# A change to a kernel

A Trainium2 kernel in raw Bass. Each change is traced through the code before it is run; then its result is given, and at the end why.

## The inputs

From the reference program:

~~~python
kernel_name = 'mk_vit_tower_d2_tok_img768_r4_dcd939'
~~~

The reference program's inputs, by name, type and shape:

~~~text
x: float32 [8, 3, 128, 128]
L0_tok_W: float32 [192, 768]
L0_tok_b: float32 [192]
L0_attn_w_inp: float32 [1, 192, 576]
L0_attn_b_inp: float32 [576]
L0_attn_w_out: float32 [1, 192, 192]
L0_attn_b_out: float32 [192]
L0_attn_omega: float32 [16, 16]
L0_ffn_Wg: float32 [192, 4]
L0_ffn_bg: float32 [4]
L0_ffn_Wge: float32 [4, 192, 8]
L0_ffn_bge: float32 [4, 8]
L0_ffn_W1: float32 [32, 192, 768]
L0_ffn_b1: float32 [32, 768]
L0_ffn_W2: float32 [32, 768, 192]
L0_ffn_b2: float32 [32, 192]
L1_attn_Wq: float32 [192, 192]
L1_attn_bq: float32 [192]
L1_attn_Wk: float32 [192, 192]
L1_attn_bk: float32 [192]
L1_attn_Wv: float32 [192, 192]
L1_attn_bv: float32 [192]
L1_attn_Wo: float32 [192, 192]
L1_attn_bo: float32 [192]
L1_ffn_gate_weight: float32 [8, 192]
L1_ffn_gate_bias: float32 [8]
L1_ffn_w1: float32 [8, 128, 192]
L1_ffn_w2: float32 [8, 192, 128]
L1_ffn_w3: float32 [8, 128, 192]
L1_ffn_sw1: float32 [128, 192]
L1_ffn_sw2: float32 [192, 128]
L1_ffn_sw3: float32 [128, 192]
~~~

## The kernel

This version passes the check below. Parts that the changes do not touch are left out, as marked.

~~~python
import math
from contextlib import ExitStack, nullcontext
import numpy as np
import concourse.bass as bass
from concourse import mybir
F32 = mybir.dt.float32
I32 = mybir.dt.int32
U32 = mybir.dt.uint32
F16 = mybir.dt.float16
ALU = mybir.AluOpType
ACT = mybir.ActivationFunctionType
X = mybir.AxisListType.X
P = 128
NIMG, NCH, IMG, PATCH = 8, 3, 128, 16
SIDE = IMG // PATCH
SEQ = SIDE * SIDE
TOK = NIMG * SEQ
NT = TOK // P
IPT = P // SEQ
D = 192
DA, DB = P, D - P
PD = NCH * PATCH * PATCH
KP = PD // P
H, HD = 12, 16
HPAD = 32
HG = P // HPAD
HB = H // HG
NPAIR = H // 2
VW = HD + 1
LN_EPS = 1e-5
RFM_EPS = 1e-6
G, EG = 4, 8
NE = G * EG
HID = 768
KH = HID // P
PICKS = 4
NOV = (TOK * PICKS) // P - 1
XW = D + DB
RING = 4
STEPS = 8
ROUNDS = NE // STEPS
OV_ROUNDS = -(-NOV // STEPS)
OVPAD = (OV_ROUNDS + 1) * STEPS
IDS_AHEAD = 4
HOT_AHEAD = 5
E1, INTER = 8, 128
N1 = E1 + 1
BIG = 1.0e30
BANK = 512
CONST = {}
_at = 0
for _name, _w in (("ident", P), ("causal", SEQ), ("future", SEQ), ("rope_cos", D), ("rope_sin", D),
                  ("before", P), ("earlier", EG), ("place", P),
                  ("ones", P), ("index", NOV), ("row", 1), ("token", NT), ("y_row", NT), ("no_row", 2), ("ov_first", OVPAD), ("ln_eps", 1), ("rfm_eps", 1)):
    CONST[_name] = (_at, _at + _w)
    _at += _w
NCONST = _at
def shape_constants():
    c = np.zeros((P, NCONST), np.float32)
    def put(name, a):
        c[:, CONST[name][0]:CONST[name][1]] = a
    row = np.arange(P)
    pos = row % SEQ
    put("ident", np.eye(P))
    put("causal", np.arange(SEQ)[None, :] >= pos[:, None])
    put("future", -BIG * (np.arange(SEQ)[None, :] > pos[:, None]))
    half = D // 2
    freq = (1.0 / (np.float32(10000.0) ** (np.arange(half, dtype=np.float32) * np.float32(2.0) / np.float32(D)))).astype(np.float32)
    ang = pos.astype(np.float32)[:, None] * freq[None, :]
    put("rope_cos", np.repeat(np.cos(ang), 2, axis=1))
    put("rope_sin", np.stack([-np.sin(ang), np.sin(ang)], axis=2).reshape(P, D))
    put("before", row[:, None] < row[None, :])
    put("earlier", EG - np.arange(EG)[None, :])
    put("place", 1 + np.arange(P)[None, :])
    put("ones", 1.0)
    put("index", np.arange(NOV)[None, :])
    put("row", row[:, None])
    put("token", row[:, None] + P * np.arange(NT)[None, :] - TOK)
    put("y_row", row[:, None] + P * np.arange(NT)[None, :] - PICKS * TOK)
    put("no_row", np.array([TOK, PICKS * TOK])[None, :])
    put("ov_first", P * np.arange(OVPAD)[None, :])
    put("ln_eps", LN_EPS)
    put("rfm_eps", RFM_EPS)
    return c
def columns(w, twice=False):
    out = np.zeros((P, 2, w.shape[1]), np.float32)
    out[:, 0], out[0:DB, 1] = w[0:DA], w[DA:D]
    if twice:
        out[DB:P, 1] = w[DA:D]
    return out
def rows_of(v):
    return np.broadcast_to(v[None, :], (P, v.shape[0]))
def by_parity(v):
    return np.repeat(v.reshape(NPAIR, 2, HD).transpose(1, 0, 2).reshape(2, D // 2), SEQ, axis=0)
def packed(*parts):
    return np.ascontiguousarray(np.concatenate([np.asarray(a, np.float32).reshape(a.shape[0], -1) for a in parts], axis=1))
def laid_out(i):
    a = {}
    x = i["x"].reshape(NIMG, NCH, SIDE, PATCH, SIDE, PATCH).transpose(1, 3, 5, 0, 2, 4).reshape(KP, P, NT, P)
    a["patches"] = packed(x.transpose(1, 2, 0, 3))
    a["tok_w"] = packed(i["L0_tok_W"].T.reshape(KP, P, D).transpose(1, 0, 2))
    omega = np.zeros((P // HD, HD, P // HD, HD), np.float32)
    for n in range(P // HD):
        omega[n, :, n, :] = i["L0_attn_omega"].T
    a["attn0_rows"] = packed(rows_of(i["L0_tok_b"]), omega.reshape(P, P), rows_of(i["L0_attn_b_out"]))
    w, b = i["L0_attn_w_inp"][0], i["L0_attn_b_inp"]
    with_b = np.concatenate([w, b[None, :]])
    wv = columns(w[:, 2 * D:])
    wv[DB, 1] = b[2 * D:]
    a["attn0_w"] = packed(with_b[:, 0:2 * D].T.reshape(3, P, D + 1).transpose(1, 0, 2), wv, columns(i["L0_attn_w_out"][0]))
    a["attn1_in"] = packed(columns(np.concatenate([i["L1_attn_Wq"], i["L1_attn_Wk"], i["L1_attn_Wv"]], axis=1), True), columns(i["L1_attn_Wo"]),
                           rows_of(i["L1_attn_bq"]), rows_of(i["L1_attn_bk"]), by_parity(i["L1_attn_bv"]), rows_of(i["L1_attn_bo"]))
    b1T = np.zeros((P, KH, NE + OVPAD), np.float32)
    b1T[:, :, 0:NE] = i["L0_ffn_b1"].reshape(NE, KH, P).transpose(2, 1, 0)
    wge = i["L0_ffn_Wge"].transpose(1, 0, 2).reshape(D, NE)
    a["route_in"] = packed(columns(np.concatenate([i["L0_ffn_Wg"], wge], axis=1), True), rows_of(i["L0_ffn_bg"]), rows_of(i["L0_ffn_bge"].reshape(NE)), b1T,
                           columns(i["L1_ffn_gate_weight"].T, True), rows_of(i["L1_ffn_gate_bias"]))
    a["expert_rows"] = packed(i["L0_ffn_b1"], i["L0_ffn_b2"])
    w1 = i["L0_ffn_W1"]
    w1_tail = w1[:, DA:D].reshape(NE, DB, 2, HID // 2).transpose(0, 2, 1, 3).reshape(NE, P, HID // 2)
    w2 = i["L0_ffn_W2"].reshape(NE, KH, P, D).transpose(0, 2, 1, 3).reshape(NE, P, KH * D)
    a["experts"] = np.ascontiguousarray(np.concatenate([w1[:, 0:DA], w1_tail, w2], axis=2))
    w1, w3, w2 = (np.concatenate([i["L1_ffn_s" + n][None], i["L1_ffn_" + n]]) for n in ("w1", "w3", "w2"))
    w13 = np.stack([w1, w3], axis=1).transpose(3, 0, 1, 2)
# ... lines 125 to 127 left out
def vit_tower(nc, dram, consts, out, dbg=None):
    es = ExitStack()
    with es:
        def sb(name, shape, dt=F32):
            return es.enter_context(nc.sbuf_tensor(name, shape, dt))
        def sem(name):
            return es.enter_context(nc.semaphore(name))
        xn_rows = nc.dram_tensor("xn_rows", (TOK, XW), F32).ap()
        y_picks = nc.dram_tensor("y_picks", (PICKS * TOK, D), F32).ap()
        cst = sb("cst", [P, NCONST])
        def const(name, rows=P, cols=None):
            a, b = CONST[name]
            return cst[0:rows, a:(b if cols is None else a + cols)]
# ... lines 141 to 145 left out
        def views(tile, *shapes):
            out, at = [], 0
            for shape in shapes:
                n = math.prod(shape)
                v = tile[:, at:at + n]
                out.append(v.rearrange("p (a b) -> p a b", a=shape[0]) if len(shape) == 2 else v)
                at += n
            return out
# ... lines 154 to 188 left out
        work_g, work_e = sb("work_g", [P, NT, G]), sb("work_e", [P, NT * G, EG])
# ... lines 190 to 197 left out
        comb = sb("comb", [P, NT, NE])
        combT = sb("combT", [NE, TOK])
# ... lines 200 to 211 left out
        pick_g, pick_e = sb("pick_g", [P, 2, NT, G]), sb("pick_e", [P, 2, NT, NE])
# ... lines 213 to 223 left out
        y_back = qk_padT[:, :, :, :].rearrange("p t j n -> p t (j n)").rearrange("p t (k d) -> p t k d", k=PICKS)
# ... lines 225 to 231 left out
        ps = es.enter_context(nc.psum_tensor("ps", [P, 8, BANK], F32))
# ... lines 233 to 251 left out
        pool_may = sem("pool_may")
        gates_centred, gates_exp, comb_ready = sem("gates_centred"), sem("gates_exp"), sem("comb_ready")
        extra_col_ready, extra_at_mm, ov_onehot_ready, ov_mm, tile_info_ready = (
            sem("extra_col_ready"), sem("extra_at_mm"), sem("ov_onehot_ready"), sem("ov_mm"), sem("tile_info_ready"))
        b1T_sb = sem("b1T_sb")
        combT_mm, combT_sb, b2_mm, b2_added = sem("combT_mm"), sem("combT_sb"), sem("b2_mm"), sem("b2_added")
        w_dma, x_dma, y_dma = ([sem(f"{n}{u}") for u in range(RING)] for n in ("w_dma", "x_dma", "y_dma"))
        rowsT_mm, rowsT_sb, up_mm, gelu_done, down_mm, y_ready = (
            sem("rowsT_mm"), sem("rowsT_sb"), sem("up_mm"), sem("gelu_done"), sem("down_mm"), sem("y_ready"))
        y_back_dma = [sem(f"y_back_dma{t}") for t in range(NT)]
        ffn_dma = sem("ffn_dma")
        qk_biased, rope_cos_part = sem("qk_biased"), sem("rope_cos_part")
# ... lines 264 to 266 left out
        out_dma = sem("out_dma")
        ident = const("ident")
        def number_of_ov_tiles(engine):
            engine.wait_ge(tile_info_ready, TILE_INFO)
            return engine.value_load(ov_tiles[0:1, 0:1], min_val=0, max_val=NOV)
        def where_tile(engine, tiles, ov_round, step):
            if ov_round is None or (isinstance(ov_round, int) and ov_round * STEPS + step < 0):
                return nullcontext()
            return engine.If(tiles > ov_round * STEPS + step)
        def is_overflow(ov_round, step):
            return ov_round is not None and not (isinstance(ov_round, int) and ov_round * STEPS + step < 0)
        def expert_of(engine, i, ov_round, step):
            if not is_overflow(ov_round, step):
                return i * STEPS + step
            return engine.value_load(tile_expert[0:1, bass.ds(ov_round * STEPS + step, 1)], min_val=0, max_val=NE - 1)
        def rounds(engine, body):
            body(0, None, True, None)
            with engine.Fori(1, ROUNDS - 1) as i:
                body(i, None, False, None)
            tiles = number_of_ov_tiles(engine)
            body(ROUNDS - 1, -1, False, tiles)
            with engine.Fori(0, OV_ROUNDS) as r:
                with engine.If(tiles > r * STEPS):
                    body(r + ROUNDS, r, False, tiles)
                engine.nop()
            return tiles
        block = es.enter_context(nc.Block())
        @block.sync
        def _(sp):
            for t in range(NT):
                sp.dma_start(patchesT[:, t].rearrange("p k n -> p (k n)"), dram["patches"][:, t * KP * P:(t + 1) * KP * P]).then_inc(x_in_dma[t], 16)
            sp.dma_start(attn0_rows[:, :], dram["attn0_rows"]).then_inc(attn0_rows_dma, 16)
            sp.dma_start(attn0_w[:, :], dram["attn0_w"]).then_inc(attn0_dma, 16)
            sp.dma_start(attn1_in[:, :], dram["attn1_in"]).then_inc(attn1_dma, 16)
            sp.dma_start(route_in[:, :], dram["route_in"]).then_inc(route_dma, 16)
            sp.dma_start(expert_rows[:, :], dram["expert_rows"]).then_inc(route_dma, 16)
            def load_expert(e, u, done):
                sp.dma_start(expert_w[:, u, :], dram["experts"][bass.ds(e, 1), :, :].rearrange("a p n -> (a p) n")).then_inc(done, 16)
            for u in range(RING):
                load_expert(u, u, w_dma[u])
            sp.dma_start(ffn1[:, :], dram["ffn1_in"]).then_inc(ffn_dma, 16)
            sp.wait_ge(xn_ready, 2 * NT)
            sp.dma_start(xn_rows.rearrange("(t p) d -> p t d", p=P), xn[:, :, :]).then_inc(xn_dma, 16)
            def feed(i, ov_round, first, tiles):
                for u in range(STEPS):
                    with where_tile(sp, tiles, ov_round, u):
                        with where_tile(sp, tiles, ov_round, u + RING):
                            sp.wait_ge(down_mm, i * STEPS + u + 1)
                            load_expert(expert_of(sp, i, ov_round, u + RING), u % RING, w_dma[u % RING])
            tiles = rounds(sp, feed)
            for u in range(RING):
                sp.wait_ge(y_dma[u], 16 * ((tiles + (NE + RING - 1 - u)) // RING))
            y_tok = y_picks[0:PICKS * TOK, :].rearrange("(k t p) d -> t p k d", k=PICKS, p=P)
            for t in range(NT):
                sp.dma_start(y_back[:, t], y_tok[t]).then_inc(y_back_dma[t], 16)
            sp.wait_ge(summed, N1)
            sp.dma_start(out.rearrange("(t i) s d -> (i s) t d", t=NT), h[:, :, :]).then_inc(out_dma, 16)
            sp.wait_ge(out_dma, 16)
        @block.gpsimd
        def _(pool):
            pool.memset(qk_pad[:, :, :, HD:HPAD], 0.0).then_inc(pads_zeroed, 1)
            pool.memset(v_bd[:, :, :, :], 0.0).then_inc(pads_zeroed, 1)
            pool.memset(att[:, :, D:XW], 0.0).then_inc(pads_zeroed, 1)
            pool.memset(xn[:, :, D + 1:XW], 0.0).then_inc(pads_zeroed, 1)
            pool.memset(xn[:, :, D:D + 1], 1.0).then_inc(pads_zeroed, 1)
            pool.wait_ge(pads_zeroed, 5)
            for par in range(2):
                pool.memset(v_bd[par * SEQ:(par + 1) * SEQ, :, :, par * VW + HD:par * VW + HD + 1], 1.0).then_inc(pads_zeroed, 1)
            pool.wait_ge(pads_zeroed, PADS)
            pool.wait_ge(const_dma, 16)
            pool.memset(x_rows[:, :, :], 0.0).then_inc(rows_zeroed, 1)
            pool.tensor_copy(place16[:, :], const("place")).then_inc(tables_ready, 1)
            pool.tensor_copy(row_codes[:, :, :, 0], const("token").unsqueeze(2).to_broadcast([P, NT, NE])).then_inc(tables_ready, 1)
            pool.wait_ge(attn0_rows_dma, 16)
            for a in range(2):
                if a == 1:
# ... lines 343 to 349 left out
                if a == 0:
                    def gather(i, u, first=False):
                        tile, x_u = i * STEPS + u, u % RING
                        pool.wait_ge(ids_sb, tile + 1)
                        if not (first and u < RING):
                            pool.wait_ge(rowsT_mm, tile - RING + 1)
                        pool.sem_inc(pool_may, 1)
                        pool.indirect_dma_start(out=x_rows[:, x_u, :], out_offset=None, in_=xn_rows,
                                                in_offset=bass.IndirectOffsetOnAxis(ap=row_ids[:, u % STEPS, 0:1], axis=0),
                                                bounds_check=TOK - 1, oob_is_err=False).then_inc(x_dma[x_u], 16)
                    def send(i, ov_round, first, tiles):
                        for u in range(STEPS):
                            with where_tile(pool, tiles, ov_round, u):
                                with where_tile(pool, tiles, ov_round, u + IDS_AHEAD):
                                    gather(i, u + IDS_AHEAD)
                                pool.wait_ge(y_ready, i * STEPS + u + 1)
                                pool.sem_inc(pool_may, 1)
                                pool.indirect_dma_start(out=y_picks, out_offset=bass.IndirectOffsetOnAxis(ap=row_ids[:, u, 1:2], axis=0),
                                                        in_=y_rows[:, u % RING, :], in_offset=None,
                                                        bounds_check=PICKS * TOK - 1, oob_is_err=False).then_inc(y_dma[u % RING], 16)
                    pool.wait_ge(rows_zeroed, 1)
                    pool.wait_ge(xn_dma, 16)
# ... lines 372 to 374 left out
                else:
                    for t in range(NT):
                        pool.wait_ge(qk_biased, t + 1)
                        pool.tensor_tensor(fexp[:, t].rearrange("p h f -> p (h f)").rearrange("p (m n) -> p m n", m=2),
                                           turned[:, t].rearrange("p (m n) -> p m n", m=2),
                                           const("rope_cos").unsqueeze(1).to_broadcast([P, 2, D]), ALU.mult).then_inc(rope_cos_part, 1)
        @block.scalar
        def _(act):
# ... lines 383 to 385 left out
            def turned_tokens(r):
                act.wait_ge(moments, (r + 1) * NT)
                act.activation(rstd[:, :, 0], mv[:, :, 1], ACT.Sqrt, bias=const("ln_eps")).then_inc(deviation, 1)
                for t in range(NT):
                    act.wait_ge(xnT_mm, r * NT + t + 1)
                    act.copy(xnT[:, :, t * P:(t + 1) * P], ps[:, TOKENS_BANK[r > 0][t], 0:2 * P].rearrange("p (c n) -> p c n", c=2)).then_inc(xnT_sb, 1)
            act.wait_ge(w_feat_mm, 1)
            for c, rows in ((0, slice(0, P)), (1, slice(0, DB + 1))):
                w = ps[rows, 4 + c, 0:3 * (P + P // HD)].rearrange("p (b n) -> p b n", b=3)
                act.copy(w_feat[rows, c, 0:2 * D].rearrange("p (b n) -> p b n", b=3), w[:, :, 0:P]).then_inc(w_feat_sb, 1)
                act.copy(w_feat[rows, c, 2 * D:].rearrange("p (b n) -> p b n", b=3), w[:, :, P:]).then_inc(w_feat_sb, 1)
            turned_tokens(0)
            def features(t):
                act.wait_ge(feat_centred, t + 1)
                act.activation(qk_pad[:, t, :, 0:HD], turned[:, t].rearrange("p (h f) -> p h f", f=HD), ACT.Exp).then_inc(qk_pad_ready, 1)
            def features_turned(t):
                act.wait_ge(qk_padT_mm, t + 1)
                bank = TURN_BANK[0][t]
                act.activation(qk_padT[:, t].rearrange("p (b j) n -> p b (j n)", b=2), ps[:, bank:bank + 2, 0:HB * P], ACT.Identity,
                               bias=const("rfm_eps")).then_inc(qk_padT_sb, 1)
            def values_out(a):
                for g in range(2):
                    act.wait_ge(v_mm, 2 * a + g + 1)
                    for q in range(2):
                        rows = slice(q * SEQ, (q + 1) * SEQ)
                        act.copy(v_bd[rows, 4 * g:4 * g + 4, :, q * VW:q * VW + HD],
                                 ps[rows, 6 + g, 0:2 * D].rearrange("p (b j d) -> p b j d", b=4, d=HD)).then_inc(v_sb, 1)
            def attention_out(a):
                for t in range(NT):
                    act.wait_ge(attT_mm, NT * a + t + 1)
                    act.copy(attT[:, t], ps[:, 2 * t + 1, 0:2 * P].rearrange("p (c n) -> p c n", c=2)).then_inc(attT_sb, 1)
            act.wait_ge(pads_zeroed, PADS)
            features(0)
# ... lines 419 to 427 left out
            def attention(a):
                for t in range(NT):
                    act.wait_ge(qk_padT_mm, NT * a + t + 1)
                    bank = TURN_BANK[a][t]
                    act.copy(qk_padT[:, t].rearrange("p (b j) n -> p b (j n)", b=2), ps[:, bank:bank + 2, 0:HB * P]).then_inc(qk_padT_sb, 1)
                for t in range(NT):
                    act.wait_ge(centred, t + 1)
                    act.activation(probs[:, t].rearrange("p h k -> p (h k)"), probs[:, t].rearrange("p h k -> p (h k)"),
                                   ACT.Exp, scale=float(HD) ** -0.5).then_inc(probs_exp, 1)
                for t in range(NT):
                    act.wait_ge(probsT_mm, t + 1)
                    act.copy(probsT[:, t].rearrange("p (b j) n -> p b (j n)", b=2), ps[:, 2 * t:2 * t + 2, 0:NPAIR // 2 * P]).then_inc(probsT_sb, 1)
                attention_out(a)
            turned_tokens(1)
            act.wait_ge(route_dma, 32)
            act.wait_ge(gates_centred, 1)
            act.activation(gates[:, 1, :], gates[:, 1, :], ACT.Exp).then_inc(gates_exp, 1)
            def gelus(i, ov_round, first, tiles):
                for u in range(STEPS):
                    tile = i * STEPS + u
                    if first and u == 1:
                        act.wait_ge(ov_mm, 1)
                        act.copy(b1T[:, :, NE:NE + NOV], ps[:, 7, 256:256 + KH * NOV].rearrange("p (c e) -> p c e", c=KH)).then_inc(b1T_sb, 1)
                        act.copy(tile_expert[0:1, 0:NOV], ps[0:1, 7, 384:384 + NOV]).then_inc(tile_info_ready, 1)
                    with where_tile(act, tiles, ov_round, u):
                        act.wait_ge(up_mm, tile + 1)
                        for c in range(KH):
                            last = act.activation(hidden[:, u % 2, c, :], ps[:, 2 + 2 * (u % 2) + c // 3, (c % 3) * P:(c % 3 + 1) * P], ACT.Gelu,
                                                  bias=b1T[:, c, bass.ds(tile, 1)])
                        last.then_inc(gelu_done, 1)
            rounds(act, gelus)
            act.wait_ge(combT_mm, 1)
            act.copy(combT[:, :], ps[0:NE, 0, 0:TOK]).then_inc(combT_sb, 1)
            turned_tokens(2)
            attention(1)
            turned_tokens(3)
            act.wait_ge(gate_mm, 1)
            act.activation(score[:, :, :].rearrange("p (t b) e -> p b t e", b=2), ps[:, 4:8:2, 0:NT // 2 * E1].rearrange("p b (t e) -> p b t e", e=E1),
                           ACT.Sigmoid).then_inc(score_ready, 1)
            def silus(n, u, first=False):
                act.wait_ge(up1_mm, n + 1)
                if not first:
                    act.wait_ge(gated_ready, n - 1)
                act.activation(silu[:, u, :], ps[:, 2 * u, :], ACT.Silu).then_inc(silu_done, 1)
            silus(0, 0, True)
            silus(1, 1, True)
            silus(2, 0)
            with act.Fori(1, N1 // 2) as i:
                silus(2 * i + 1, 1)
                silus(2 * i + 2, 0)
        @block.tensor
        def _(pe):
            pe.wait_ge(wtok_dma, 16)
            for t in range(NT):
# ... lines 482 to 493 left out
            def turn_tokens(r):
                for t in range(NT):
                    pe.wait_ge(xn_ready, r * NT + t + 1)
                    for c in range(2):
                        last = nc.tensor.transpose(ps[:, TOKENS_BANK[r > 0][t], c * P:(c + 1) * P], xn[:, t, c * P:(c + 1) * P], ident)
                    last.then_inc(xnT_mm, 1)
            v_bank = {0: 6, 1: 7}
            def values_dst(b, q):
                return ps[q * SEQ:(q + 1) * SEQ, v_bank[b // 4], (b % 4) * (D // 2):(b % 4 + 1) * (D // 2)]
            def values_main(w):
                for b in range(NIMG):
                    for q in range(2):
                        nc.tensor.matmul(values_dst(b, q), xnT[:, 0, b * SEQ:(b + 1) * SEQ], w[:, 0, q], start=(b % 4 == 0), stop=False, skip_group_check=True)
            def values_with_bias_row(wv):
                w = wv.rearrange("p c (j q d) -> p c q j d", q=2, d=HD)
                values_main(w)
                rows = slice(0, DB + 1)
                for b in range(NIMG):
                    for q in range(2):
                        last = nc.tensor.matmul(values_dst(b, q), xnT[rows, 1, b * SEQ:(b + 1) * SEQ], w[rows, 1, q], start=False, stop=True, skip_group_check=True)
                last.then_inc(v_mm, 2)
            def values(wv):
                w = wv.rearrange("p c (j q d) -> p c q j d", q=2, d=HD)
                values_main(w)
                for k in range(NIMG // 2):
                    for b in (k, k + 4):
                        rows = slice(b // 4 * DB, (b // 4 + 1) * DB)
                        for q in range(2):
                            last = nc.tensor.matmul(values_dst(b, q), xnT[rows, 1, b * SEQ:(b + 1) * SEQ], w[rows, 1, q], start=False, stop=True, skip_group_check=True)
                last.then_inc(v_mm, 2)
# ... lines 524 to 534 left out
            def turn_heads(a, t):
                for j in range(2 * HB):
                    last = nc.tensor.transpose(ps[:, TURN_BANK[a][t] + j // HB, (j % HB) * P:(j % HB + 1) * P],
                                               qk_pad[:, t].rearrange("p h f -> p (h f)")[:, j * P:(j + 1) * P], ident)
                last.then_inc(qk_padT_mm, 1)
            def scores_by_key(t):
                for j in range(HB):
                    for b in range(IPT):
                        for i in range(HG):
                            rows, cols, half = slice(i * HPAD, i * HPAD + HD), slice(b * SEQ, (b + 1) * SEQ), slice(i % 2 * SEQ, (i % 2 + 1) * SEQ)
                            last = nc.tensor.matmul(ps[half, 2 * t + i // 2, (j * IPT + b) * SEQ:(j * IPT + b + 1) * SEQ],
                                                    qk_padT[rows, t, HB + j, cols], qk_padT[rows, t, j, cols], start=True, stop=True)
                last.then_inc(scores_mm, 1)
# ... lines 548 to 583 left out
            def attention(a):
                for t in range(NT):
                    pe.wait_ge(qk_pad_ready, NT * a + t + 1)
                    if TURN_BANK[a][t] in TURN_BANK[a][:t]:
                        pe.wait_ge(qk_padT_sb, NT * a + TURN_BANK[a].index(TURN_BANK[a][t]) + 1)
                    if a == 1 and t == 2:
                        pe.wait_ge(qk_biased, NT)
                    turn_heads(a, t)
                for t in range(NT):
                    if t == 0:
                        pe.wait_ge(qk_padT_sb, NT * a + (3 if a else NT))
                    if t == 1:
                        pe.wait_ge(qk_padT_sb, NT * a + NT)
                        pe.wait_ge(v_sb, 4 * (a + 1))
                    if t >= 2:
                        pe.wait_ge(scores_read, NT * a + t - 1)
                    for i in range(HG):
                        for j in range(HB):
                            for b in range(IPT):
                                rows, cols = slice(i * HPAD, i * HPAD + HD), slice(b * SEQ, (b + 1) * SEQ)
                                last = nc.tensor.matmul(ps[b * SEQ:(b + 1) * SEQ, 4 * (t % 2) + i, j * SEQ:(j + 1) * SEQ],
                                                        qk_padT[rows, t, j, cols], qk_padT[rows, t, HB + j, cols], start=True, stop=True)
                    last.then_inc(scores_mm, 1)
                for t in range(NT):
                    pe.wait_ge(scores_read, NT * a + (3 if t < 2 else 4))
                    if a == 1:
                        pe.wait_ge(probs_exp, t + 1)
                    for j in range(NPAIR):
                        last = nc.tensor.transpose(ps[:, 2 * t + j // 3, (j % 3) * P:(j % 3 + 1) * P],
                                                   probs[:, t, 2 * j:2 * j + 2, :].rearrange("p h k -> p (h k)"), ident)
                    last.then_inc(probsT_mm, 1)
                pe.wait_ge(v_sb, 4 * (a + 1))
                for t in range(NT):
                    pe.wait_ge(probsT_sb, t + 1)
                    for b in range(IPT):
                        for j in range(NPAIR):
                            last = nc.tensor.matmul(ps[b * SEQ:(b + 1) * SEQ, 2 * t, j * 2 * VW:(j + 1) * 2 * VW],
                                                    probsT[:, t, j, b * SEQ:(b + 1) * SEQ], v_bd[:, IPT * t + b, j, :], start=True, stop=True)
                    last.then_inc(att_mm, 1)
                attention_out(a)
# ... lines 624 to 639 left out
            nc.tensor.matmul(seen[:, 0:NT], const("before"), chosen[:, :, :], start=True, stop=False)
# ... lines 641 to 648 left out
            def ids_in(i, step, ov_round=None):
                tile, b = i * STEPS + step, step % 2
                pe.wait_ge(onehot_ready, tile + 1)
                if not (isinstance(tile, int) and tile < 2):
                    pe.wait_ge(ids_sb, tile - 1)
                one = bass.ds(expert_of(pe, i, ov_round, step), 1)
                for t in range(NT):
                    last = nc.tensor.matmul(ps[:, b, 2 * P:2 * P + 2], onehot[:, b, t, :], row_codes[:, t, one, :], start=(t == 0), stop=(t == NT - 1))
                last.then_inc(ids_mm, 1)
            def rows_in(i, u):
                b, x_u = u % 2, u % RING
                pe.wait_ge(x_dma[x_u], 16 * (i * (STEPS // RING) + u // RING + 1))
                for c in range(2):
                    last = nc.tensor.transpose(ps[:, b, c * P:(c + 1) * P], x_rows[:, x_u, c * P:(c + 1) * P], ident)
                last.then_inc(rowsT_mm, 1)
            def up_in(i, u):
# ... lines 665 to 673 left out
                        rows = slice(half * DB, (half + 1) * DB)
                        last = nc.tensor.matmul(ps[:, 2 + 2 * buf + half, c * P:(c + 1) * P], w1_tail[rows, w_u, c * P:(c + 1) * P],
                                                x_rowsT[rows, buf, 1, :], start=False, stop=True, skip_group_check=True)
                last.then_inc(up_mm, 1)
            def experts(i, ov_round, first, tiles):
                for u in range(STEPS):
                    with where_tile(pe, tiles, ov_round, u):
                        with where_tile(pe, tiles, ov_round, u + 1):
                            up_in(i, u + 1)
                        with where_tile(pe, tiles, ov_round, u + IDS_AHEAD):
                            ids_in(i, u + IDS_AHEAD, ov_round)
                        with where_tile(pe, tiles, ov_round, u + 2):
                            rows_in(i, u + 2)
                        if first and u == 0:
                            pe.wait_ge(ov_onehot_ready, 1)
                            for c in range(KH):
                                nc.tensor.matmul(ps[:, 7, 256 + c * NOV:256 + (c + 1) * NOV], b1_rows[:, c * P:(c + 1) * P], ov_onehot[:, :], start=True, stop=True)
                            nc.tensor.matmul(ps[0:1, 7, 384:384 + NOV], const("row", NE), ov_onehot[:, :], start=True, stop=True).then_inc(ov_mm, 1)
                        if first and u == 1:
                            pe.wait_ge(tile_info_ready, TILE_INFO)
                            pe.wait_ge(b1T_sb, 1)
                        pe.wait_ge(gelu_done, i * STEPS + u + 1)
                        if not (first and u < 2):
                            pe.wait_ge(y_ready, i * STEPS + u - 1)
                        for c in range(KH):
                            last = nc.tensor.matmul(ps[:, 6 + u % 2, 0:D], hidden[:, u % 2, c, :], w2[:, u % RING, c, :], start=(c == 0), stop=(c == KH - 1))
                        last.then_inc(down_mm, 1)
            pe.wait_ge(tables_ready, 2)
            for u in range(IDS_AHEAD):
                ids_in(0, u)
            pe.wait_ge(ids_sb, 3)
            rows_in(0, 0)
            pe.wait_ge(ids_sb, 4)
            rows_in(0, 1)
            up_in(0, 0)
            pe.wait_ge(extra_col_ready, 1)
            nc.tensor.matmul(ps[0:NE, 6, 1:2], const("before", NE, NE), extra_col[:, :], start=True, stop=True).then_inc(extra_at_mm, 1)
            tiles = rounds(pe, experts)
            pe.wait_ge(y_ready, tiles + NE)
            pe.wait_ge(comb_ready, 1)
            for t in range(NT):
                last = nc.tensor.transpose(ps[0:NE, 0, t * P:(t + 1) * P], comb[:, t, :], ident)
            last.then_inc(combT_mm, 1)
            pe.wait_ge(combT_sb, 1)
            for t in range(NT):
                last = nc.tensor.matmul(ps[:, 2 + t // 2, (t % 2) * D:(t % 2 + 1) * D], combT[:, t * P:(t + 1) * P], b2_rows[:, :], start=True, stop=True)
            last.then_inc(b2_mm, 1)
            pe.wait_ge(b2_added, 2)
            turn_tokens(2)
            pe.wait_ge(attn1_dma, 16)
            for pair in range(0, NT, 2):
                for t in (pair, pair + 1):
                    pe.wait_ge(xnT_sb, 2 * NT + (NT if t == 3 else t + 1))
                    nc.tensor.matmul(ps[:, t, 0:2 * D], xnT[:, 0, t * P:(t + 1) * P], wqkv1[:, 0, 0:2 * D], start=True, stop=False)
                for t in (pair, pair + 1):
                    rows = slice(t % 2 * DB, (t % 2 + 1) * DB)
                    nc.tensor.matmul(ps[:, t, 0:2 * D], xnT[rows, 1, t * P:(t + 1) * P], wqkv1[rows, 1, 0:2 * D], start=False, stop=True).then_inc(qk_mm, 1)
            values(wqkv1[:, :, 2 * D:3 * D])
            attention(1)
            turn_tokens(3)
            pe.wait_ge(ffn_dma, 16)
            def gate_out(t):
                return ps[:, 4 + 2 * (t % 2), t // 2 * E1:(t // 2 + 1) * E1]
            for t in range(NT):
# ... lines 738 to 742 left out
            last.then_inc(gate_mm, 1)
            def up1(n, u, first=False):
                if not first:
                    pe.wait_ge(gated_ready, n - 1)
                w, wt = w13T[:, n], w13T_tail[:, n]
                for m in range(2):
                    nc.tensor.matmul(ps[:, 2 * u + m, :], w[:, m, :], xnT[:, 0, :], start=True, stop=False)
                for m in range(2):
                    rows = slice(m * DB, (m + 1) * DB)
                    last = nc.tensor.matmul(ps[:, 2 * u + m, :], wt[rows, :], xnT[rows, 1, :], start=False, stop=True)
                last.then_inc(up1_mm, 1)
            def down1(n, u, first=False):
                pe.wait_ge(gated_ready, n + 1)
                if not first:
                    pe.wait_ge(summed, n - 1)
                w = w2T[:, n]
                for t in range(NT):
                    last = nc.tensor.matmul(ps[:, 6 - 2 * u + t // 2, (t % 2) * D:(t % 2 + 1) * D], gated[:, u, t * P:(t + 1) * P], w, start=True, stop=True)
                last.then_inc(down1_mm, 1)
# ... lines 762 to 774 left out
        def _(dve):
            steps = [0]
            def step(ins):
                steps[0] += 1
                ins.then_inc(dve_step, 1)
                return steps[0]
            def after(n):
                dve.wait_ge(dve_step, n)
            def layer_norm(r):
                dve.wait_ge(deviation, r + 1)
                after(step(dve.reciprocal(rstd[:, :, 0], rstd[:, :, 0])))
                for t in range(NT):
                    ins = dve.tensor_scalar(xn[:, t, 0:D], h[:, t], mv[:, t, 0:1], rstd[:, t], ALU.subtract, ALU.mult)
                    if r == 0:
                        ins.then_inc(xn_ready, 1)
                        continue
                    dve.tensor_scalar(xn[:, t, D:XW], h[:, t, DA:D], mv[:, t, 0:1], rstd[:, t], ALU.subtract, ALU.mult).then_inc(xn_ready, 1)
            def token_moments(r, t):
                dve.wait_ge(h_ready, r * NT + t + 1)
                after(step(dve.bn_stats(stats[:, t], h[:, t])))
                dve.bn_aggr(mv[:, t], stats[:, t]).then_inc(moments, 1)
            def values_out(a):
                for g in range(2):
                    dve.wait_ge(v_mm, 2 * a + g + 1)
                    for q in range(2):
                        rows = slice(q * SEQ, (q + 1) * SEQ)
                        dve.tensor_tensor(v_bd[rows, 4 * g:4 * g + 4, :, q * VW:q * VW + HD],
                                          ps[rows, 6 + g, 0:2 * D].rearrange("p (b j d) -> p b j d", b=4, d=HD),
                                          bv1[rows, :].rearrange("p (j d) -> p j d", d=HD).unsqueeze(1).to_broadcast([SEQ, 4, NPAIR, HD]),
                                          ALU.add).then_inc(v_sb, 1)
            def attention(a):
                for t in range(NT):
                    dve.wait_ge(scores_mm, NT * a + t + 1)
                    src = ps[:, 4 * (t % 2):4 * (t % 2) + 4, 0:HB * SEQ].rearrange("p i (j k) -> p i j k", j=HB)
                    dst = probs[:, t].rearrange("p (j i) k -> p i j k", i=HG)
                    mask = const("future").unsqueeze(1).unsqueeze(1).to_broadcast([P, HG, HB, SEQ])
                    dve.tensor_tensor(dst, src, mask, ALU.add).then_inc(scores_read, 1)
                    dve.wait_ge(scores_read, NT * a + t + 1)
                    after(step(dve.tensor_reduce(rowmax[:, t], probs[:, t], X, ALU.max)))
                    dve.tensor_tensor(probs[:, t], probs[:, t], rowmax[:, t].unsqueeze(2).to_broadcast([P, H, SEQ]), ALU.subtract).then_inc(centred, 1)
                attention_out(a)
            def attention_out(a):
                for t in range(NT):
# ... lines 818 to 824 left out
                    dve.tensor_tensor(att[:, t, 0:D].rearrange("p (h c) -> p h c", c=HD), o[:, :, 0:HD],
                                      rden[:, t].unsqueeze(2).to_broadcast([P, H, HD]), ALU.mult).then_inc(att_ready, 1)
                for t in range(NT):
                    dve.wait_ge(proj_mm, NT * a + t + 1)
# ... lines 829 to 832 left out
            dve.wait_ge(attn0_rows_dma, 16)
            dve.tensor_scalar(omega_bd[:, 0:P], omega_raw, float(HD) ** -0.25, None, ALU.mult).then_inc(omega_sb, 1)
            dve.wait_ge(omega_sb, 1)
            dve.tensor_reduce(omega_bd[:, P:], omega_bd[:, 0:P].rearrange("p (h f) -> p h f", f=HD), X, ALU.add).then_inc(omega_step, 1)
            dve.wait_ge(omega_step, 1)
            dve.tensor_scalar(omega_bd[:, P:], omega_bd[:, P:], 0.5, None, ALU.mult).then_inc(omega_sb, 1)
            for t in range(NT):
                dve.wait_ge(embed_mm, t + 1)
# ... lines 841 to 852 left out
            for t in range(NT):
                dve.wait_ge(scores_mm, t + 1)
                dve.tensor_tensor(probsT[:, t].rearrange("p (g j) (b q) -> p g (j b) q", g=2, b=IPT),
                                  ps[:, 2 * t:2 * t + 2, 0:HB * IPT * SEQ].rearrange("p g (m q) -> p g m q", q=SEQ),
                                  const("causal").unsqueeze(1).unsqueeze(1).to_broadcast([P, 2, HB * IPT, SEQ]), ALU.mult).then_inc(scores_read, 1)
            attention_out(0)
            layer_norm(1)
# ... lines 860 to 865 left out
            def top2(jobs):
                def each(ins):
                    after([step(ins(*job)) for job in jobs][-1])
                for r in range(2):
# ... lines 870 to 873 left out
                    each(lambda v, hot, work, rest, best, at, n: dve.tensor_tensor(
                        work, work, const("earlier")[:, EG - n:EG].unsqueeze(1).to_broadcast(list(work.shape)), ALU.mult))
                    each(lambda v, hot, work, rest, best, at, n: dve.tensor_reduce(at, work, X, ALU.max))
                    each(lambda v, hot, work, rest, best, at, n: dve.tensor_tensor(
                        hot[r], work, at.unsqueeze(2).to_broadcast(list(work.shape)), ALU.is_equal))
                    if r == 0:
                        each(lambda v, hot, work, rest, best, at, n: dve.scalar_tensor_tensor(
                            out=rest, in0=hot[0], scalar=-BIG, in1=v, op0=ALU.mult, op1=ALU.add))
            def group_job(values):
                return (values, [pick_g[:, r] for r in range(2)], work_g[:, :, :], rest_g[:, :, :],
                        [best[:, r, 0:NT] for r in range(2)], first_of[:, 0:NT], G)
            by_group = "p t (g e) -> p (t g) e"
            hot_e = [pick_e[:, r].rearrange(by_group, g=G) for r in range(2)]
            top2([group_job(ggl[:, :, :]),
                  (gel[:, :, :], hot_e, work_e[:, :, :], rest_e[:, :, :], [best[:, r, NT:] for r in range(2)], first_of[:, NT:], EG)])
            step(dve.tensor_tensor(sel_g[:, :, :], pick_g[:, 0], pick_g[:, 1], ALU.add))
            after(step(dve.tensor_tensor(sel_e[:, :, :], hot_e[0], hot_e[1], ALU.add)))
            def by_expert(x):
                return x.rearrange("p t g -> p (t g)").unsqueeze(2).to_broadcast([P, NT * G, EG])
            dve.tensor_tensor(chosen[:, :, :].rearrange(by_group, g=G), sel_e[:, :, :], by_expert(sel_g[:, :, :]), ALU.mult).then_inc(chosen_ready, 1)
            dve.tensor_tensor(gates[:, 1, :], best[:, 1, :], best[:, 0, :], ALU.subtract).then_inc(gates_centred, 1)
            dve.wait_ge(tables_ready, 2)
            codes = row_codes[:, :, :, 1].rearrange(by_group, g=G)
            after(step(dve.scalar_tensor_tensor(out=work_e[:, :, :].rearrange("p (t g) e -> p t (g e)", t=NT), in0=pick_e[:, 1], scalar=float(TOK),
                                                in1=const("y_row").unsqueeze(2).to_broadcast([P, NT, NE]), op0=ALU.mult, op1=ALU.add)))
            codes_done = step(dve.scalar_tensor_tensor(out=codes, in0=by_expert(pick_g[:, 1]), scalar=float(2 * TOK), in1=work_e[:, :, :], op0=ALU.mult, op1=ALU.add))
            step(dve.memset(extra[:, 0:1], 0.0))
            dve.wait_ge(counts_mm, 1)
            count, place = ps[:, 7, NT * NE:(NT + 1) * NE], ps[:, 7, 0:NT * NE].rearrange("p (t e) -> p t e", t=NT)
            after(step(dve.scalar_tensor_tensor(out=home_place[:, :, :], in0=place, scalar=1.0, in1=chosen[:, :, :], op0=ALU.add, op1=ALU.mult)))
            after(codes_done)
            def mark(i, step_, ov_round=None):
                tile, b = i * STEPS + step_, step_ % 2
                if not (isinstance(tile, int) and tile < 2):
                    dve.wait_ge(ids_mm, tile - 1)
                where = place16[:, :].unsqueeze(1).to_broadcast([P, NT, P])
                one = bass.ds(expert_of(dve, i, ov_round, step_), 1)
                if is_overflow(ov_round, step_):
                    ins = dve.scalar_tensor_tensor(out=onehot[:, b], in0=ov_place[:, :, one].to_broadcast([P, NT, P]),
                                                   scalar=const("ov_first")[:, bass.ds(ov_round * STEPS + step_, 1)], in1=where, op0=ALU.subtract, op1=ALU.is_equal)
                else:
                    ins = dve.tensor_tensor(onehot[:, b], home_place[:, :, one].to_broadcast([P, NT, P]), where, ALU.is_equal)
                ins.then_inc(onehot_ready, 1)
            def ids_out(i, step_, first=False):
                tile = i * STEPS + step_
                dve.wait_ge(ids_mm, tile + 1)
                if not (first and step_ < STEPS):
                    dve.wait_ge(y_dma[step_ % RING], 16 * (i * (STEPS // RING) + step_ // RING - 1))
                dve.tensor_tensor(row_ids[:, step_ % STEPS, :], ps[:, step_ % 2, 2 * P:2 * P + 2], const("no_row"), ALU.add).then_inc(ids_sb, 1)
            def rows_out(u):
                dve.tensor_copy(x_rowsT[:, u % 2], ps[:, u % 2, 0:2 * P].rearrange("p (c n) -> p c n", c=2)).then_inc(rowsT_sb, 1)
# ... lines 925 to 929 left out
            def extra_tiles(dst, src):
                after(step(dve.tensor_scalar(dst, src, float(P), None, ALU.is_gt)))
                for m in range(2, NT):
                    ins = dve.scalar_tensor_tensor(out=dst, in0=src, scalar=float(m * P), in1=dst, op0=ALU.is_gt, op1=ALU.add)
                    if m < NT - 1:
                        after(step(ins))
                return ins
# ... lines 937 to 940 left out
            after(step(extra_tiles(extra[:, 1:1 + NE], count)))
            after(step(dve.tensor_tensor_scan(extra_sum[:, :], const("ones", P, 1 + NE), extra[:, :], 0.0, ALU.mult, ALU.add)))
            dve.wait_ge(rowsT_mm, 2)
            rows_out(1)
# ... lines 945 to 950 left out
            dve.scalar_tensor_tensor(out=ov_onehot[:, :], in0=const("index", NE), scalar=extra_end[:, 0:1], in1=ov_from[:, :],
                                     op0=ALU.is_lt, op1=ALU.mult).then_inc(ov_onehot_ready, 1)
            def ov_places():
                after(step(dve.tensor_scalar(ov_shift[:, :], extra_sum[:, 0:NE], float(P), float(P), ALU.mult, ALU.subtract)))
                after(step(dve.tensor_tensor(ov_place[:, :, :], home_place[:, :, :], ov_shift[:, :].unsqueeze(1).to_broadcast([P, NT, NE]), ALU.add)))
                after(step(dve.tensor_tensor(ov_place[:, :, :], ov_place[:, :, :], chosen[:, :, :], ALU.mult)))
# ... lines 957 to 967 left out
            def combine_weights():
                for r in range(2):
                    step(dve.tensor_tensor(group_gate[:, r], pick_g[:, r], gates[:, r, 0:NT].unsqueeze(2).to_broadcast([P, NT, G]), ALU.mult))
                work = [work_e[:, :, :], rest_e[:, :, :]]
                for r in range(2):
                    n = step(dve.tensor_tensor(work[r], hot_e[r], gates[:, r, NT:].unsqueeze(2).to_broadcast([P, NT * G, EG]), ALU.mult))
                after(n)
                step(dve.tensor_tensor(group_gate[:, 0], group_gate[:, 0], group_gate[:, 1], ALU.add))
                after(step(dve.tensor_tensor(work[0], work[0], work[1], ALU.add)))
                dve.tensor_tensor(comb[:, :, :].rearrange(by_group, g=G), work[0], by_expert(group_gate[:, 0]), ALU.mult).then_inc(comb_ready, 1)
            def results(i, ov_round, first, tiles):
                for u in range(STEPS):
                    with where_tile(dve, tiles, ov_round, u):
# ... lines 981 to 1000 left out
            for pair in range(0, NT, 2):
                dve.wait_ge(y_back_dma[pair], 16)
                dve.wait_ge(y_back_dma[pair + 1], 16)
                for k in range(PICKS):
                    for t in (pair, pair + 1):
# ... lines 1006 to 1038 left out
            top2([group_job(group_sum[:, :, :])])
            after(step(dve.tensor_tensor(sel_g[:, :, :], pick_g[:, 0], pick_g[:, 1], ALU.add)))
            after(step(dve.tensor_scalar(shut[:, :, :], sel_g[:, :, :], 1.0, BIG, ALU.subtract, ALU.mult)))
            b3 = biased[:, :, :].rearrange("p t (g e) -> p (t g) e", g=G)
            after(step(dve.tensor_tensor(b3, b3, shut[:, :, :].rearrange("p t g -> p (t g)").unsqueeze(2).to_broadcast([P, NT * G, E1 // G]), ALU.add)))
            top2([(biased[:, :, :], chosen_1, work_e[:, 0:NT, :], rest_e[:, 0:NT, :], [best[:, r, 0:NT] for r in range(2)], first_of[:, 0:NT], E1)])
            after(step(dve.tensor_tensor(cw[:, :, :], chosen_1[0], chosen_1[1], ALU.add)))
            after(step(dve.tensor_tensor(cw[:, :, :], cw[:, :, :], score[:, :, :], ALU.mult)))
            after(step(dve.tensor_reduce(score_sum[:, :], cw[:, :, :], X, ALU.add)))
            after(step(dve.tensor_scalar(score_sum[:, :], score_sum[:, :], 1e-6, None, ALU.add)))
            after(step(dve.reciprocal(score_sum[:, :], score_sum[:, :])))
            after(step(dve.tensor_tensor(cw[:, :, :], cw[:, :, :], score_sum[:, :].unsqueeze(2).to_broadcast([P, NT, E1]), ALU.mult)))
            def gate_product(n, u, first=False):
                dve.wait_ge(silu_done, n + 1)
                if not first:
                    dve.wait_ge(down1_mm, n - 1)
                dve.tensor_tensor(gated[:, u, :], silu[:, u, :], ps[:, 2 * u + 1, :], ALU.mult).then_inc(gated_ready, 1)
            def add_expert(n, u):
                dve.wait_ge(down1_mm, n + 1)
                dve.wait_ge(summed, n)
                for t in range(NT):
                    ins = dve.scalar_tensor_tensor(out=h[:, t], in0=ps[:, 6 - 2 * u + t // 2, (t % 2) * D:(t % 2 + 1) * D],
                                                   scalar=cw[:, t, bass.ds(n - 1, 1)], in1=h[:, t], op0=ALU.mult, op1=ALU.add)
                ins.then_inc(summed, 1)
            gate_product(0, 0, True)
            gate_product(1, 1, True)
            dve.wait_ge(down1_mm, 1)
            dve.wait_ge(h_ready, LAST_H * NT)
            for g in range(2):
                hg = h[:, 2 * g:2 * g + 2, :]
                ins = dve.tensor_tensor(hg, ps[:, 6 + g, 0:2 * D].rearrange("p (t d) -> p t d", t=2), hg, ALU.add)
            ins.then_inc(summed, 1)
            gate_product(2, 0)
            add_expert(1, 1)
            with dve.Fori(1, N1 // 2) as i:
                gate_product(2 * i + 1, 1)
                add_expert(2 * i, 0)
                gate_product(2 * i + 2, 0)
                add_expert(2 * i + 1, 1)
            add_expert(N1 - 1, 0)
TILE_INFO = 2
PADS = 7
TURN_BANK = ((4, 6, 4, 6), (4, 0, 2, 4))
TOKENS_BANK = ((4, 5, 6, 7), (1, 3, 5, 7))
LAST_H = 4
def kernel(**inputs):
    import concourse.bacc as bacc
    from concourse.bass_utils import run_bass_kernel_spmd
    nc = bacc.Bacc("TRN2", target_bir_lowering=False, num_devices=1)
    arrays = {f"in_{name}": a for name, a in laid_out({n: np.asarray(v) for n, v in inputs.items()}).items()}
    dram = {name[3:]: nc.dram_tensor(name, a.shape, F32, kind="ExternalInput").ap() for name, a in arrays.items()}
    arrays["shape_constants"] = shape_constants()
    consts = nc.dram_tensor("shape_constants", (P, NCONST), F32, kind="ExternalInput").ap()
    out = nc.dram_tensor("out", (NIMG, SEQ, D), F32, kind="ExternalOutput").ap()
    vit_tower(nc, dram, consts, out)
    return run_bass_kernel_spmd(nc, [arrays], core_ids=[0]).results[0]["out"]
~~~

## The check

Each version is built for the chip and then run in the instruction-level simulator with its race detector on. The run must end, and the outputs must be finite and agree with the reference within bounds. A version can fail by a data race, a semaphore race, a deadlock, NaN or inf, wrong values, a read of memory that it has not written, or a refusal by the build. The simulator fills memory that was never written with NaN and refuses most reads of bytes that still belong to an earlier tile.

## Change 1, to the kernel above

~~~diff
--- before.py
+++ after.py
@@ -76,7 +76,7 @@
     put("index", np.arange(NOV)[None, :])
     put("row", row[:, None])
     put("token", row[:, None] + P * np.arange(NT)[None, :] - TOK)
-    put("y_row", row[:, None] + P * np.arange(NT)[None, :] - PICKS * TOK)
+    put("y_row", PICKS * (row[:, None] + P * np.arange(NT)[None, :] - TOK))
     put("no_row", np.array([TOK, PICKS * TOK])[None, :])
     put("ov_first", P * np.arange(OVPAD)[None, :])
     put("ln_eps", LN_EPS)
@@ -285,10 +285,11 @@
                 body(i, None, False, None)
             tiles = number_of_ov_tiles(engine)
             body(ROUNDS - 1, -1, False, tiles)
-            with engine.Fori(0, OV_ROUNDS) as r:
-                with engine.If(tiles > r * STEPS):
-                    body(r + ROUNDS, r, False, tiles)
-                engine.nop()
+            with engine.If(tiles > 0):
+                with engine.Fori(0, OV_ROUNDS) as r:
+                    with engine.If(tiles > r * STEPS):
+                        body(r + ROUNDS, r, False, tiles)
+                    engine.nop()
             return tiles
         block = es.enter_context(nc.Block())
         @block.sync
@@ -316,9 +317,9 @@
             tiles = rounds(sp, feed)
             for u in range(RING):
                 sp.wait_ge(y_dma[u], 16 * ((tiles + (NE + RING - 1 - u)) // RING))
-            y_tok = y_picks[0:PICKS * TOK, :].rearrange("(k t p) d -> t p k d", k=PICKS, p=P)
-            for t in range(NT):
-                sp.dma_start(y_back[:, t], y_tok[t]).then_inc(y_back_dma[t], 16)
+            y_tok = y_picks.rearrange("(t p k) d -> t p (k d)", p=P, k=PICKS)
+            for t in range(NT):
+                sp.dma_start(y_back[:, t].rearrange("p k d -> p (k d)"), y_tok[t]).then_inc(y_back_dma[t], 16)
             sp.wait_ge(summed, N1)
             sp.dma_start(out.rearrange("(t i) s d -> (i s) t d", t=NT), h[:, :, :]).then_inc(out_dma, 16)
             sp.wait_ge(out_dma, 16)
@@ -455,9 +456,10 @@
                             last = act.activation(hidden[:, u % 2, c, :], ps[:, 2 + 2 * (u % 2) + c // 3, (c % 3) * P:(c % 3 + 1) * P], ACT.Gelu,
                                                   bias=b1T[:, c, bass.ds(tile, 1)])
                         last.then_inc(gelu_done, 1)
+                    if first and u == COMB_STEP:
+                        act.wait_ge(combT_mm, 1)
+                        act.copy(combT[:, :].rearrange("e (b n) -> e b n", b=2), ps[0:NE, 6:8, 2 * P:4 * P]).then_inc(combT_sb, 1)
             rounds(act, gelus)
-            act.wait_ge(combT_mm, 1)
-            act.copy(combT[:, :], ps[0:NE, 0, 0:TOK]).then_inc(combT_sb, 1)
             turned_tokens(2)
             attention(1)
             turned_tokens(3)
@@ -692,6 +694,11 @@
                         if first and u == 1:
                             pe.wait_ge(tile_info_ready, TILE_INFO)
                             pe.wait_ge(b1T_sb, 1)
+                        if first and u == COMB_STEP:
+                            pe.wait_ge(comb_ready, 1)
+                            for t in range(NT):
+                                last = nc.tensor.transpose(ps[0:NE, 6 + t // 2, (2 + t % 2) * P:(3 + t % 2) * P], comb[:, t, :], ident)
+                            last.then_inc(combT_mm, 1)
                         pe.wait_ge(gelu_done, i * STEPS + u + 1)
                         if not (first and u < 2):
                             pe.wait_ge(y_ready, i * STEPS + u - 1)
@@ -710,10 +717,6 @@
             nc.tensor.matmul(ps[0:NE, 6, 1:2], const("before", NE, NE), extra_col[:, :], start=True, stop=True).then_inc(extra_at_mm, 1)
             tiles = rounds(pe, experts)
             pe.wait_ge(y_ready, tiles + NE)
-            pe.wait_ge(comb_ready, 1)
-            for t in range(NT):
-                last = nc.tensor.transpose(ps[0:NE, 0, t * P:(t + 1) * P], comb[:, t, :], ident)
-            last.then_inc(combT_mm, 1)
             pe.wait_ge(combT_sb, 1)
             for t in range(NT):
                 last = nc.tensor.matmul(ps[:, 2 + t // 2, (t % 2) * D:(t % 2 + 1) * D], combT[:, t * P:(t + 1) * P], b2_rows[:, :], start=True, stop=True)
@@ -894,9 +897,9 @@
             dve.tensor_tensor(gates[:, 1, :], best[:, 1, :], best[:, 0, :], ALU.subtract).then_inc(gates_centred, 1)
             dve.wait_ge(tables_ready, 2)
             codes = row_codes[:, :, :, 1].rearrange(by_group, g=G)
-            after(step(dve.scalar_tensor_tensor(out=work_e[:, :, :].rearrange("p (t g) e -> p t (g e)", t=NT), in0=pick_e[:, 1], scalar=float(TOK),
+            after(step(dve.scalar_tensor_tensor(out=work_e[:, :, :].rearrange("p (t g) e -> p t (g e)", t=NT), in0=pick_e[:, 1], scalar=1.0,
                                                 in1=const("y_row").unsqueeze(2).to_broadcast([P, NT, NE]), op0=ALU.mult, op1=ALU.add)))
-            codes_done = step(dve.scalar_tensor_tensor(out=codes, in0=by_expert(pick_g[:, 1]), scalar=float(2 * TOK), in1=work_e[:, :, :], op0=ALU.mult, op1=ALU.add))
+            codes_done = step(dve.scalar_tensor_tensor(out=codes, in0=by_expert(pick_g[:, 1]), scalar=2.0, in1=work_e[:, :, :], op0=ALU.mult, op1=ALU.add))
             step(dve.memset(extra[:, 0:1], 0.0))
             dve.wait_ge(counts_mm, 1)
             count, place = ps[:, 7, NT * NE:(NT + 1) * NE], ps[:, 7, 0:NT * NE].rearrange("p (t e) -> p t e", t=NT)
@@ -1077,6 +1080,7 @@
                 add_expert(2 * i + 1, 1)
             add_expert(N1 - 1, 0)
 TILE_INFO = 2
+COMB_STEP = 3
 PADS = 7
 TURN_BANK = ((4, 6, 4, 6), (4, 0, 2, 4))
 TOKENS_BANK = ((4, 5, 6, 7), (1, 3, 5, 7))
~~~

### Trace

1. The hunks, in order.
- H1: `y_row` becomes `PICKS * (token - TOK)`; same width NT in `cst`.
- H2: `rounds` wraps the overflow `Fori` in `engine.If(tiles > 0)` on every engine that calls it.
- H3: `y_picks` is read back as `(t p k) d`, into `y_back[:, t]` flattened to `p (k d)`; `y_back_dma[t]`.
- H4: ScalarE copies `ps[0:NE, 6:8, 256:512]` to `combT` inside `gelus` at first round, u = 3; the old copy from bank 0 goes; `combT_mm`, `combT_sb`.
- H5: TensorE waits `comb_ready` and transposes `comb` into banks 6 and 7 at first round, u = 3.
- H6: the old `comb_ready` wait and the transposes into bank 0 go.
- H7: the code multipliers `TOK`, `2*TOK` become 1.0, 2.0.
- H8: `COMB_STEP = 3`.

2. Row codes (H1, H7, H3). TOK = 512, NT = 4, PICKS = 4. The code is `4*(token - 512) + pick_e[1] + 2*pick_g[1]`. `ids_out` adds `no_row[1]` = 2048, so a filled place gives row `4*token + k`, k in 0..3. Token 0, k = 0 gives 0; token 511, k = 3 gives 2047 = `bounds_check`. An empty place sums to 0 and gives 2048, out of bounds, with `oob_is_err=False`. The read `(t p k)` addresses `(t*128 + p)*4 + k`, the same number. `y_back[:, t]` was made from `(j n)` = 6*128 = 768 = 4*192 contiguous elements, so `p (k d)` regroups. Writer and reader agree, and k means what it meant before.

3. H2. With `tiles` = 0 the old loop ran no body, since `tiles > r*8` failed for every r; with `tiles` > 0 the loop runs unchanged. No semaphore count changes. The new element is an `If` around a `Fori`; the Trainium skill does not say how the builder treats that, and no finding rests on it.

4. Shapes and legality of H4, H5. NE = 32. The transpose of `comb[:, t, :]` [128, 32] gives [32, 128]: t = 0 bank 6 columns 256:384, t = 1 bank 6 columns 384:512, t = 2 and 3 the same columns of bank 7; partitions 0..31. The copy reads `[32, 2, 256]`; `combT` as `e b n` has token `b*256 + n`, so b = 0 holds t = 0, 1 and b = 1 holds t = 2, 3. All bytes read are written by the four transposes, and `act.wait_ge(combT_mm, 1)` orders the read after them. PSUM out for TensorE, PSUM in and SBUF out for ScalarE: legal.

5. Do the transposes overwrite live bytes? Bank 7 columns 256..345 (KH*NOV = 6*15 = 90) and 384..398 hold the overflow tables written at u = 0. ScalarE copies them at u = 1, incrementing `b1T_sb` and `tile_info_ready`. TensorE passes `pe.wait_ge(tile_info_ready, TILE_INFO)` and `pe.wait_ge(b1T_sb, 1)` at u = 1, before u = 3. `TILE_INFO` = 2 and one increment is the printed copy; the other is in left-out lines. `count` and `place` sit at bank 7 columns 0..159, below 256. The down results sit at columns 0..191. No byte overlap remains.

6. Accumulation bits. The down group of tile 2 (bank 6) is fully issued before the transposes, and tile 3's group (bank 7) starts after them with `start=(c == 0)`. MATMULs complete in program order, so no open group in banks 6 or 7 loses its bits.

7. Can `pe.wait_ge(comb_ready, 1)` at u = 3 block for ever? The call of `combine_weights` is in left-out lines (partly `results`), so its position is not known. At this wait TensorE has issued down matmuls for tiles 0..2, `up_in` to tile 4, `ids_in` to tile 7, `rows_in` to tile 5. If VectorE reaches `combine_weights` needing no more than that, there is no cycle. ScalarE's `act.wait_ge(combT_mm, 1)` follows `gelu_done` = 4, and TensorE issues the transposes before waiting on that count, so the printed lines form no cycle.

8. Do the transposes share a bank with a VectorE read? Tile n's down result lands in `ps[:, 6 + u % 2, 0:D]`, all 128 partitions, and is evacuated before `y_ready` reaches n+1; that read is in the left-out body of `results`. The printed guard `pe.wait_ge(y_ready, i * STEPS + u - 1)` shows its role: u = 2 waits 1 (tile 0, bank 6), u = 3 waits 2 (tile 1, bank 7). The new block stands above that wait. So when the transposes issue, TensorE's own waits on `y_ready` give only `y_ready` >= 1; `comb_ready` may imply more.
- Tile 1's evacuation of bank 7 is ordered before transposes t = 2, 3 only if VectorE increments `comb_ready` after it.
- Tile 2's evacuation of bank 6 is released by `down_mm` = 3, from the matmul issued directly before the block. Transposes t = 0, 1 write bank 6 quadrant 0 next. It is ordered only if `comb_ready` follows tile 2's evacuation.
No printed line closes this. The Trainium skill, "PSUM — Partial Sum Buffer", states that two engines on one bank and quadrant collide even at disjoint columns, reads against reads included.

9. Does the ScalarE copy share banks with TensorE writes? This check needs printed lines only. ScalarE order at u = 3: six gelus of tile 3, `gelu_done` = 4, wait `combT_mm`, copy from banks 6 and 7, partitions 0..31. TensorE at u = 3: transposes, `pe.wait_ge(gelu_done, 4)`, `pe.wait_ge(y_ready, 2)`, then six matmuls into `ps[:, 7, 0:D]`, partitions 0..127. Both sides are released by the same events: `combT_mm` = 1 and the end of tile 3's gelus. TensorE waits `combT_sb` only after `rounds`. ScalarE does not wait `down_mm` = 4. So the copy's read of bank 7 quadrant 0 and the writes of tile 3 into bank 7 quadrant 0 have no order in either direction. The columns differ (256:512 against 0:192), which by the rule in step 8 does not help. The earlier copy from bank 7 at u = 1 has exactly such a guard, `pe.wait_ge(b1T_sb, 1)` ahead of the down matmuls; the new copy has none.

10. Later neighbours. Tile 4's down matmuls into bank 6 wait `gelu_done` >= 5, incremented by a ScalarE activation queued after the copy; ScalarE's queue is strict FIFO. The evacuations of tile 2 (bank 6) and tile 3 (bank 7) have no printed wait on `combT_sb`, so they may also meet the copy in quadrant 0.

11. Removed block (H6). Gone with it are `pe.wait_ge(comb_ready, 1)`, which moved, and ScalarE's `combT_mm` wait, which moved. `pe.wait_ge(y_ready, tiles + NE)` and `pe.wait_ge(combT_sb, 1)` stay, so the `b2` matmuls read `combT` after its write. Each of the three semaphores is still incremented once, because `first` is true only in round 0.

12. Weighing. Row codes, shapes and counts hold. The missing order of step 9 exists on every schedule: a ScalarE read and TensorE writes on bank 7 quadrant 0 with no semaphore between them. Step 8 is a possible earlier conflict of the same kind. A deadlock (step 7) or a build refusal (step 3) would depend on unseen lines or builder behaviour and ranks lower. If the detector compared bytes only, the disjoint columns would let the version through. The forecast is a PSUM bank conflict in round 0 at u = 3.

Verdict before the run: it fails with a data race (chance of passing: 27 in 100).

### Result

The version failed with a data race.

~~~text
PsumBankConflict: PSUM bank conflict (core 0): PE WRITE(ps) and the earlier DVE READ(ps) both use PSUM bank 6, partitions 0-31, and nothing orders them: the earlier instruction is DVE instruction #160 and engine PE is only synchronized with DVE instructions through #156.
Prior Instruction I-5708 : DVE TensorCopy wait:S[down_mm]>=3 out=[dt.float32@fexp_set+896:[[1536, 128], [1, 192]]] in=[dt.float32@ps_set+3072:[[4096, 128], [1, 192]]]  update:S[y_ready]++1
Current Instruction I-2913 :  PE Matmult wait:S[comb_ready]>=1 out=[dt.float32@ps_set+3328:[[4096, 32], [1, 128]]] in=[dt.float32@cst_set:[[1084, 128], [1, 128]], dt.float32@comb_set:[[128, 128], [1, 32]]] start_tensor_calc=True stop_tensor_calc=True is_transpose=True tile_size=(128, 32) tile_position=(0, 0) 
~~~

## Trying a fix

Step 8 found it: the PE write is the `comb` transpose into bank 6, and DVE #160 is tile 2's evacuation, beyond #156 covered by `comb_ready`. PE must wait `y_ready` 3 first. Step 9's copy is mended too, by waiting `combT_sb` before tile 3's down matmuls.

~~~diff
--- before.py
+++ after.py
@@ -697,7 +697,9 @@
                         if first and u == COMB_STEP:
                             pe.wait_ge(comb_ready, 1)
+                            pe.wait_ge(y_ready, u)
                             for t in range(NT):
                                 last = nc.tensor.transpose(ps[0:NE, 6 + t // 2, (2 + t % 2) * P:(3 + t % 2) * P], comb[:, t, :], ident)
                             last.then_inc(combT_mm, 1)
+                            pe.wait_ge(combT_sb, 1)
                         pe.wait_ge(gelu_done, i * STEPS + u + 1)
                         if not (first and u < 2):
~~~

At `u` = 3, `y_ready` 3 covers the evacuations of tiles 0 to 2, so both banks are free. `combT_sb` then puts tile 3's matmuls, and the later evacuations released by `down_mm`, after the copy. The copy needs only `up_mm` 4 and `combT_mm`, both already issued. No count changes. The left-out body of `results` likely needs nothing later from PE before `y_ready` 3; a deadlock there, or a hidden fault in the `If` around `Fori`, remains the risk. Chance of passing: 88 in 100.

The patched version passed the check.

The pass confirms that the two waits together satisfy the check and that neither deadlocks; no run tested the `combT_sb` wait alone, and the patched version was not run on a chip. The patch cures the fault and keeps the change, giving up the overlap of tile 3's down matmuls with the copy. "#156 covered by `comb_ready`" says too much: #156 ends the synchronization from all waits. The forecast guessed at `results`.

## Why change 1 failed

The deciding rule is in the Trainium skill, "PSUM — Partial Sum Buffer": two engines on one bank × quadrant collide even at disjoint columns. Before the change, bank 6's next write was tile 4's down group, behind `pe.wait_ge(y_ready, i * STEPS + u - 1)`, and the `comb` transposes used bank 0 behind `pe.wait_ge(y_ready, tiles + NE)`. On a chip, overlap in time gives `PSUM_COLLISION`, status 1004 and mostly wrong data for the reader (not run).

The trace in hindsight. The verdict rested on step 9's pair (ScalarE copy against tile 3's matmuls in bank 7), which the message does not report; no run shows it alone, and the patched version orders it. The reported pair is step 8's second bullet, ranked in step 12 as merely possible because it rested on left-out `results` lines. False in step 8: "the matmul issued directly before the block"; `up_in` for tile 4, `ids_in` for tile 7 and `rows_in` for tile 5 stand between. Step 8's "only if" on `comb_ready` is also too narrow: `ids_in` for tile 7 waits `onehot_ready` 8 and `ids_sb` 6, both raised by VectorE, so those waits could have given the order as well; the message shows that no wait before the first transpose reaches the reported copy. The failing run settles that `comb_ready` does not follow tile 2's copy, that the nested `If` of step 3 built, that step 7's wait was met, and that the detector checks banks, not only bytes.

To carry over. When a TensorE write is moved into spare columns of a PSUM bank that a rotating result also uses, find the last evacuation of that bank and quadrant and check that some wait of TensorE before the new write, on that evacuation's own semaphore or on one that implies it, puts the write after it. Check the new reader of those columns in the same way against the matmuls and the evacuations of the other engines in that bank and quadrant.
